# State-space layer, then routed mixture-of-experts feed-forward with residual adds

A Trainium2 kernel in raw Bass, and a series of changes to it. Each change is traced through the code, then its result is given.

The kernel runs one program per engine, and semaphores with running counts order them. A first loop over L = 16 steps normalises rows on DVE, transposes and projects them on PE in split-precision passes, and evacuates on ACT; chunk sums gather in bank67. A four-round carry scan over both batches then yields the starting states, and a second loop steps the states, applies gate and output projection, normalises again and computes router logits. SP stores the rows to scratch, and Pool gathers them by expert in tiles of 256 tokens. Per tile PE makes eight hidden chunks in bank[0] to bank[3], ACT and DVE square them, PE projects into bank67, DVE adds the residual and Pool scatters the result.

## The inputs

The reference program's inputs, by name, type and shape:

~~~text
L0_attn_x: float32 [2, 2048, 256]
L0_attn_W_in: float32 [256, 64]
L0_attn_b_in: float32 [64]
L0_attn_W_gate: float32 [256, 256]
L0_attn_b_gate: float32 [256]
L0_attn_W_out: float32 [256, 256]
L0_attn_b_out: float32 [256]
L0_attn_A: float32 [64, 64]
L0_attn_Bm: float32 [64, 64]
L0_attn_C: float32 [256, 64]
L0_attn_D: float32 [256, 64]
L0_ffn_router_w: float32 [8, 256]
L0_ffn_expert_fc: float32 [8, 256, 1024]
L0_ffn_expert_proj: float32 [8, 256, 1024]
~~~

## The kernel

This version passes the check below. Parts that the changes do not touch are left out, as marked.

~~~python
from contextlib import ExitStack
import concourse.bass as bass
from concourse import mybir
ALU = mybir.AluOpType
ACT = mybir.ActivationFunctionType
F32 = mybir.dt.float32
F32R = mybir.dt.float32r
I32 = mybir.dt.int32
U32 = mybir.dt.uint32
AX_X = mybir.AxisListType.X
P = 128
def ssm_moe_kernel(nc, x, w_in, b_in, w_gate, b_gate, w_out, b_out, a_mat, ab_t, b_mat, c_t, d_t,
                   router_t, fc, proj, out):
    NB, T, D = x.shape
    S = a_mat.shape[0]
    NE = router_t.shape[1]
    HD = fc.shape[3]
    KC = D // P
    HC = HD // P
    NJ = P
    L = T // NJ
    NR = NB * L
    NTOK = NB * T
    BC = NB * NJ
    ROW = D + 2
    TT = 2 * P
    NT = NTOK // TT + NE - 1
    NSLOT = 2 * (NT + 2)
    WC = KC * HD + HC * D
    EPS = 1e-5
    assert NB == 2 and KC == 2 and S == 64 and L == 16 and HC == 8 and NE == 8 and BC == TT
    x_rows = x.rearrange("b (j i) d -> j b i d", i=L)
    scratch = nc.dram_tensor("x1_rows", (NTOK + 1, ROW), F32, kind="Internal").ap()
    scratch_rows = scratch[0:NTOK, :].rearrange("(b j i) w -> j b i w", b=NB, i=L)
    with ExitStack() as ctx:
        def sem(name):
            return ctx.enter_context(nc.semaphore(name))
        def allocator(stack):
            def sb(name, shape, dt=F32):
                return stack.enter_context(nc.sbuf_tensor(name, shape, dt))
            return sb
# ... lines 42 to 136 left out
        bank = [ctx.enter_context(nc.psum_tensor(f"bank{n}", [P, 512], F32)) for n in range(6)]
        bank67 = ctx.enter_context(nc.psum_tensor("bank67", [P, 2, 512], F32))
# ... lines 139 to 207 left out
        QI = L // 4
        R_COUNT = 15
        NWL = 16 * 13
        HALF = WC // 2
        def wait_apart(engine, *waits):
            for s, value in waits:
                engine.wait_ge(s, value)
            engine.sem_inc(s_tick, 1)
        @block.sync
        def _(sp):
            sp.dma_start(ab_t_s[:], ab_t).then_inc(s_ab, 16)
            sp.dma_start(powers[:, L - 1, :], a_mat).then_inc(s_ab, 16)
            for q in range(4):
                for b in range(NB):
                    sp.dma_start(rows[:, b, q * QI:(q + 1) * QI, 0:D],
                                 x_rows[:, b, q * QI:(q + 1) * QI, :]).then_inc(s_x[q], 16)
            for n in range(2):
                sp.dma_start(w_in_s[:, :, n * S:(n + 1) * S],
                             w_in.rearrange("(k p) s -> p k s", p=P)).then_inc(s_wl, 16)
            sp.dma_start(w_gate_s[:], w_gate.rearrange("(k p) s -> p k s", p=P)).then_inc(s_wl, 16)
            with nc.allow_non_contiguous_dma(reason="bias vectors"):
                for n in range(2):
                    sp.dma_start(b_in_s[n * S:(n + 1) * S, :],
                                 b_in.rearrange("(p o) -> p o", o=1)).then_inc(s_wl, 16)
                sp.dma_start(b_gate_s[:], b_gate.rearrange("(k p) -> p k", p=P)).then_inc(s_wl, 16)
            sp.dma_start(c_t_s[:], c_t).then_inc(s_wl, 16)
            sp.dma_start(d_t_s[S:2 * S, :], d_t).then_inc(s_wl, 16)
            sp.dma_start(step_w[0:S, :], a_mat).then_inc(s_wl, 16)
            sp.dma_start(step_w[S:2 * S, :], b_mat).then_inc(s_wl, 16)
            sp.dma_start(w_out_s[:], w_out.rearrange("(k p) s -> p k s", p=P)).then_inc(s_wl, 16)
            sp.dma_start(router_s[:], router_t.rearrange("(k p) s -> p k s", p=P)).then_inc(s_wl, 16)
            sp.dma_start(b_out_s[:], b_out.rearrange("(o d) -> o d", o=1).to_broadcast([P, D])).then_inc(s_wl, 16)
            sp.dma_start(wraw[:, 0:KC * HD], fc[0].rearrange("p k h -> p (k h)")).then_inc(s_raw, 16)
            sp.dma_start(wraw[:, KC * HD:], proj[0].rearrange("p k d -> p (k d)")).then_inc(s_raw, 16)
            for q in range(4):
                sp.wait_ge(s_nm, (q + 1) * QI)
                sp.wait_ge(s_rc, (q + 1) * QI)
                sp.dma_start(scratch_rows[:, :, q * QI:(q + 1) * QI, :],
                             rows[:, :, q * QI:(q + 1) * QI, :]).then_inc(s_st, 16)
            with sp.Fori(0, NE - 1) as e:
                sp.wait_ge(s_wsp, e + 1)
                sp.wait_ge(s_wsd, e + 1)
                sp.dma_start(wraw[:, 0:KC * HD],
                             fc[bass.ds(e + 1, 1)].rearrange("o p k h -> p (o k h)")).then_inc(s_raw, 16)
                sp.dma_start(wraw[:, KC * HD:],
                             proj[bass.ds(e + 1, 1)].rearrange("o p k d -> p (o k d)")).then_inc(s_raw, 16)
        @block.gpsimd
        def _(pool):
            pool.memset(zero_row[:], 0.0).then_inc(s_const, 1)
            pool.memset(ones[:], 1.0).then_inc(s_const, 1)
            pool.wait_ge(s_const, 2)
            pool.dma_start(scratch[NTOK:NTOK + 1, :], zero_row[:]).then_inc(s_out, 32)
            pool.affine_select(out=ident[:], in_=ones[:], compare_op=ALU.is_equal, fill=0.0, base=0,
                               pattern=[[-1, P]], channel_multiplier=1).then_inc(s_const, 1)
            pool.wait_ge(s_const, 3)
            pool.tensor_copy(powers[:, L, :], ident[0:S, 0:S]).then_inc(s_const, 1)
            pool.memset(eps_s[:], EPS).then_inc(s_const, 1)
            pool.affine_select(out=tri[:], in_=ones[:], compare_op=ALU.is_gt, fill=0.0, base=0,
                               pattern=[[1, P]], channel_multiplier=-1).then_inc(s_const, 1)
            pool.iota(prefer[:], pattern=[[-1, NE]], base=NE, channel_multiplier=0,
                      allow_small_or_imprecise_dtypes=True).then_inc(s_const, 1)
            pool.iota(lane[:], pattern=[[1, P]], base=0, channel_multiplier=0,
                      allow_small_or_imprecise_dtypes=True).then_inc(s_const, 1)
            pool.iota(token[:], pattern=[[1, L], [T, NB]], base=-NTOK, channel_multiplier=L,
                      allow_small_or_imprecise_dtypes=True).then_inc(s_const, 1)
            pool.wait_ge(s_wl, NWL)
            pool.tensor_scalar(w_in_h[:], w_in_s[:], 1.0, 0.0, ALU.mult, ALU.add).then_inc(s_split, 1)
            pool.tensor_scalar(w_gate_h[:], w_gate_s[:], 1.0, 0.0, ALU.mult, ALU.add).then_inc(s_split, 1)
            pool.wait_ge(s_split, 2)
            pool.tensor_tensor(w_in_l[:], w_in_s[:], w_in_h[:].bitcast(F32), ALU.subtract).then_inc(s_split, 1)
            pool.tensor_tensor(w_gate_l[:], w_gate_s[:], w_gate_h[:].bitcast(F32), ALU.subtract).then_inc(s_split, 1)
            def split_weights(par, nth):
                wait_apart(pool, (s_raw, (nth + 1) * 32))
                for n in range(2):
                    c = slice(n * HALF, (n + 1) * HALF)
                    pool.tensor_scalar(wh[par][:, c], wraw[:, c], 1.0, 0.0, ALU.mult, ALU.add).then_inc(s_wsh, 1)
                pool.wait_ge(s_wsh, (nth + 1) * 2)
                c = slice(HALF, WC)
                pool.tensor_tensor(wl[par][:, c], wraw[:, c], wh[par][:, c].bitcast(F32),
                                   ALU.subtract).then_inc(s_wsp, 1)
            with pool.Fori(0, L) as i:
                pool.wait_ge(s_xn, i + 1)
                for b in range(NB):
                    row = rows[:, b, bass.ds(i, 1), 0:D].rearrange("p o d -> p (o d)")
                    last = pool.tensor_tensor(row, row, b_out_s[:], ALU.add)
                last.then_inc(s_bias, 1)
            split_weights(0, 0)
            pool.wait_ge(s_ids, 1)
            pool.wait_ge(s_st, 16 * 4)
            pool.wait_ge(s_out, 32)
            def fetch(t):
                pool.tensor_copy(id_in[:], ids[:, bass.ds(t * 2, 2)]).then_inc(s_idc, 1)
                wait_apart(pool, (s_idc, t + 1))
                for h in range(2):
                    pool.indirect_dma_start(fetched[:, h, :], None, scratch[:, :],
                                            bass.IndirectOffsetOnAxis(ap=id_in[:, h:h + 1], axis=0)) \
                        .then_inc(s_in, 16)
            def store(t):
                pool.tensor_copy(id_out[:], ids[:, bass.ds(t * 2, 2)]).then_inc(s_odc, 1)
                wait_apart(pool, (s_odc, t + 1), (s_res, t + 2))
                for h in range(2):
                    pool.indirect_dma_start(out[:, :], bass.IndirectOffsetOnAxis(ap=id_out[:, h:h + 1], axis=0),
                                            result[:, h, :], None, bounds_check=NTOK - 1, oob_is_err=False) \
                        .then_inc(s_out, 16)
            fetch(0)
            pool.wait_ge(s_xe, 1)
            fetch(1)
            def expert_tiles(e):
                first = pool.value_load(bounds[0:1, bass.ds(e, 1)], min_val=0, max_val=NT - 1)
                end = pool.value_load(bounds[0:1, bass.ds(e + 1, 1)], min_val=1, max_val=NT)
                return first, end
            def run_tiles(first, end):
                with pool.Fori(first, end) as t:
                    pool.wait_ge(s_xe, t + 2)
                    fetch(t + 2)
                    pool.wait_ge(s_out, t * 32 + 32)
                    store(t)
            with pool.Fori(0, NE // 2 - 1) as q:
                for par in range(2):
                    e = q * 2 + par
                    first, end = expert_tiles(e)
                    pool.wait_ge(s_pj, first + 1)
                    split_weights(1 - par, e + 1)
                    run_tiles(first, end)
            first, end = expert_tiles(NE - 2)
            pool.wait_ge(s_pj, first + 1)
            split_weights(1, NE - 1)
            run_tiles(first, end)
            first, end = expert_tiles(NE - 1)
            run_tiles(first, end)
            pool.wait_ge(s_out, end * 32 + 32)
        @block.scalar
        def _(act):
            def copies(n, pairs):
                act.wait_ge(s_pmm, n)
                for dst, src in pairs:
                    last = act.copy(dst, src)
                last.then_inc(s_pcp, 1)
            for n, m in enumerate((1, 2, 4, 8)):
# ... lines 347 to 349 left out
                if m == 8:
                    pairs.append((carry_w[:, 0, :], bank[5][0:S, 0:S]))
                copies(n + 1, pairs)
            copies(5, [(chunk_w[:, 0:8, :].rearrange("p k s -> p (k s)"), bank[0][0:S, :]),
                       (chunk_w[:, 8:16, :].rearrange("p k s -> p (k s)"), bank[1][0:S, :])])
            for r in range(3):
                copies(6 + 2 * r, [(carry_w[:, 3 * r + 1, :], bank[5][0:S, 0:S]),
                                   (carry_t[:, 2 * r, :], bank[2][0:S, 0:S])])
                pairs = [(carry_w[:, 3 * r + 2:3 * r + 4, :].rearrange("p k s -> p (k s)"), bank[5][0:S, 0:2 * S])]
                if r < 2:
                    pairs.append((carry_t[:, 2 * r + 1, :], bank[2][0:S, 0:S]))
                copies(7 + 2 * r, pairs)
            act.wait_ge(s_const, 5)
            act.wait_ge(s_stat, 6)
            act.activation(std[:], var[:], ACT.Sqrt, bias=eps_s[:, 0:1]).then_inc(s_std, 1)
            act.wait_ge(s_wl, NWL)
            def high1(i, par, free):
                act.wait_ge(s_xt, i + 1)
                if free:
                    act.wait_ge(s_g, i - 1)
                act.copy(xt_h[:, par, :, :].rearrange("p k c -> p (k c)"), bank[par][:, :]).then_inc(s_xth, 1)
            def block_a(i, par, free, more=True):
                act.wait_ge(s_u, i + 1)
                if free:
                    act.wait_ge(s_e, i - 1)
                act.activation(u_rows[:, par, :], bank[2][0:S, 0:BC], ACT.Identity, bias=b_in_s[0:S, 0:1])
                act.activation(hu[S:2 * S, bass.ds(i, 1), :].rearrange("p o c -> p (o c)"), bank[2][S:2 * S, 0:BC],
                               ACT.Identity, bias=b_in_s[S:2 * S, 0:1]).then_inc(s_us, 1)
                if more:
                    high1(i + 1, 1 - par, free or par == 1)
                act.wait_ge(s_g, i + 1)
                for m in range(KC):
                    last = act.activation(gate[:, m, bass.ds(i, 1), :].rearrange("p o c -> p (o c)"),
                                          bank[3 + par][:, m * BC:(m + 1) * BC], ACT.Sigmoid,
                                          bias=b_gate_s[:, m:m + 1])
                last.then_inc(s_gs, 1)
            high1(0, 0, False)
            block_a(0, 0, False)
            block_a(1, 1, False)
            with act.Fori(1, L // 2 - 1) as q:
                for par in range(2):
                    block_a(q * 2 + par, par, True)
            block_a(L - 2, 0, True)
            block_a(L - 1, 1, True, more=False)
            def block_b(i, par, upto=4 * L):
                if upto == 4 * L or upto < L - 1:
                    act.wait_ge(s_h, i + 1)
                    act.copy(hu[0:S, bass.ds(i + 1, 1), 0:NJ].rearrange("p o c -> p (o c)"),
                             bank[2][0:S, 0:NJ]).then_inc(s_hs0, 1)
                if upto == 4 * L or 1 <= upto < L + 1:
                    act.wait_ge(s_mv, i)
                    if upto >= 3:
                        act.wait_ge(s_rc, i - 2)
                    act.activation(std2[:, 1 - par, :], mv2[:, 1 - par, :, 1], ACT.Sqrt,
                                   bias=eps_s[:, 0:1]).then_inc(s_std2, 1)
                if upto == 4 * L or 3 <= upto < L + 3:
                    act.wait_ge(s_xt2, i - 2)
                    if upto >= 5:
                        act.wait_ge(s_lg, i - 4)
                    act.copy(x2t[:, 1 - par, :, :].rearrange("p k c -> p (k c)"),
                             bank[1 - par][:, :]).then_inc(s_x2s, 1)
            for i in range(6):
                block_b(i, i % 2, i)
            with act.Fori(3, L // 2 - 1) as q:
                for par in range(2):
                    block_b(q * 2 + par, par)
# ... lines 416 to 419 left out
            def high_x(t):
                act.wait_ge(s_xet, t + 1)
                act.copy(xe_h[:].rearrange("p k c -> p (k c)"), bank[4][:, :]).then_inc(s_xeh, 1)
            act.wait_ge(s_ids, 1)
            high_x(0)
            with act.Fori(0, NE) as e:
                first = act.value_load(bounds[0:1, bass.ds(e, 1)], min_val=0, max_val=NT - 1)
                end = act.value_load(bounds[0:1, bass.ds(e + 1, 1)], min_val=1, max_val=NT)
                with act.Fori(first, end) as t:
                    def square(c):
                        act.wait_ge(s_relu, t * HC + (c + 1))
                        act.activation(hid_h[:, c, :], relu_s[:, c % 4, :], ACT.Square).then_inc(s_sqh, 1)
                    for c in range(HC):
                        act.wait_ge(s_fc, t * HC + (c + 1))
                        if c >= 4:
                            act.wait_ge(s_sqs, t * HC + (c - 3))
                        else:
                            act.wait_ge(s_xel, t + 1)
                        act.activation(relu_s[:, c % 4, :], bank[c % 4][:, 0:TT], ACT.Relu).then_inc(s_relu, 1)
                        if c >= 1:
                            square(c - 1)
                    square(HC - 1)
                    high_x(t + 1)
        @block.tensor
        def _(pe):
            def three_pass(dst, lhs, rhs, start, stop):
                pe.matmul(dst, lhs[1], rhs[0], start=start, stop=False)
                pe.matmul(dst, lhs[0], rhs[1], start=False, stop=False)
                return pe.matmul(dst, lhs[0], rhs[0], start=False, stop=stop)
            def one(dst, lhs, rhs):
                return pe.matmul(dst, lhs, rhs, start=True, stop=True)
            pe.wait_ge(s_ab, 32)
            at, bt = ab_t_s[:, 0:S], ab_t_s[:, S:2 * S]
# ... lines 453 to 459 left out
            pe.wait_ge(s_pcp, 4)
            pe.wait_ge(s_const, 4)
            one(bank[0][0:S, :], bt, powers[:, 1:9, :].rearrange("p k s -> p (k s)"))
            one(bank[1][0:S, :], bt, powers[:, 9:17, :].rearrange("p k s -> p (k s)")).then_inc(s_pmm, 1)
# ... lines 464 to 477 left out
            one(bank[3][:, 0:D], ab_t_s[:], c_t_s[:]).then_inc(s_yc, 1)
            def turn(src, par, done):
                for k in range(KC):
                    for b in range(NB):
                        last = pe.transpose(bank[par][:, k * BC + b * NJ:k * BC + (b + 1) * NJ],
                                            src[:, par, b, k * P:(k + 1) * P], ident[:])
                last.then_inc(done, 1)
            def turn_a(i, par, free):
                pe.wait_ge(s_xn, i + 1)
                if free:
                    pe.wait_ge(s_xtl, i - 1)
                turn(xn, par, s_xt)
            def block_a(i, par, nth):
                pe.wait_ge(s_xtl, i + 1)
                xs = lambda k: (xt_h[:, par, k, :], xt_l[:, par, k, :])
                if nth:
                    pe.wait_ge(s_us, i)
                for k in range(KC):
                    last = three_pass(bank[2][:, 0:BC], (w_in_h[:, k, :], w_in_l[:, k, :]), xs(k), k == 0, k == KC - 1)
                last.then_inc(s_u, 1)
                if nth >= 2:
                    pe.wait_ge(s_gs, i - 1)
                for m in range(KC):
                    for k in range(KC):
                        w = (w_gate_h[:, k, m * P:(m + 1) * P], w_gate_l[:, k, m * P:(m + 1) * P])
                        last = three_pass(bank[3 + par][:, m * BC:(m + 1) * BC], w, xs(k), k == 0, k == KC - 1)
                last.then_inc(s_g, 1)
                pe.wait_ge(s_us, i + 1)
                for b in range(NB):
                    last = pe.matmul(bank67[:, b, 0:S], u_rows[:, par, b * NJ:(b + 1) * NJ],
                                     chunk_w[:, bass.ds(i, 1), :].rearrange("p o s -> p (o s)"),
                                     start=(nth == 0), stop=(nth == L - 1))
                last.then_inc(s_e, 1)
            pe.wait_ge(s_split, 4)
            pe.wait_ge(s_pcp, 11)
            turn_a(0, 0, False)
            turn_a(1, 1, False)
            pe.wait_ge(s_ycs, 2)
            block_a(0, 0, 0)
            turn_a(2, 0, True)
            block_a(1, 1, 1)
            with pe.Fori(1, L // 2 - 1) as q:
                for par in range(2):
                    i = q * 2 + par
                    turn_a(i + 1, 1 - par, True)
                    block_a(i, par, 2)
            turn_a(L - 1, 1, True)
            block_a(L - 2, 0, L - 2)
            block_a(L - 1, 1, L - 1)
            pe.wait_ge(s_ecp, 1)
            for b in range(NB):
                pe.transpose(bank[b][0:S, 0:NJ], sums_t[:, b, :], ident[:]).then_inc(s_cmm, 1)
            for r in range(4):
                terms = range(1, 4 if r < 3 else 2)
                for b in range(NB):
                    pe.wait_ge(s_ccp, r * NB + b + 1)
                    for k in terms:
                        far = k * 4 ** r
                        last = pe.matmul(bank[b][0:S, far:NJ], carry_w[:, 3 * r + k - 1, :],
                                         carry[:, r % 2, b, 0:NJ - far], start=(k == 1), stop=(k == terms[-1]))
                    last.then_inc(s_cmm, 1)
            def block_b(i, par, upto=4 * L):
                live = lambda lo, hi: upto == 4 * L or lo <= upto < hi
                if live(0, L - 1):
                    if upto == 0:
                        pe.wait_ge(s_ccp, 5 * NB)
                    else:
                        pe.wait_ge(s_hs0, i)
                        pe.wait_ge(s_hs1, i)
                    for b, dst in enumerate((bank[2][0:S, 0:NJ], bank67[0:S, 1, 0:NJ])):
                        last = one(dst, step_w[:], hu[:, bass.ds(i, 1), b * NJ:(b + 1) * NJ]
                                   .rearrange("p o c -> p (o c)"))
                    last.then_inc(s_h, 1)
                if live(0, L):
                    if upto == L - 1:
                        pe.wait_ge(s_hs0, i)
                        pe.wait_ge(s_hs1, i)
                    if upto >= 2:
                        pe.wait_ge(s_yg, i - 1)
                    for m in range(KC):
                        last = one(bank[3 + par][:, m * BC:(m + 1) * BC], ycat[:, m * P:(m + 1) * P],
                                   hu[:, bass.ds(i, 1), :].rearrange("p o c -> p (o c)"))
                    last.then_inc(s_y, 1)
                if live(1, L + 1):
                    pe.wait_ge(s_yg, i)
                    if upto >= 2:
                        pe.wait_ge(s_x1, i - 1)
                    for b in range(NB):
                        for m in range(KC):
                            last = pe.matmul(bank[5][:, b * D:(b + 1) * D], yg[:, 1 - par, m, b * NJ:(b + 1) * NJ],
                                             w_out_s[:, m, :], start=(m == 0), stop=(m == KC - 1))
                    last.then_inc(s_o, 1)
                if live(3, L + 3):
                    pe.wait_ge(s_xn2, i - 2)
                    if upto >= 5:
                        pe.wait_ge(s_x2s, i - 4)
                    turn(xn, 1 - par, s_xt2)
                if live(4, L + 4):
                    pe.wait_ge(s_x2s, i - 3)
                    for b in range(NB):
                        for k in range(KC):
                            last = pe.matmul(bank67[:, 0, bass.ds(i * (NB * NE) + (b * NE - 4 * NB * NE), NE)],
                                             x2t[:, par, k, b * NJ:(b + 1) * NJ], router_s[:, k, :],
                                             start=(k == 0), stop=(k == KC - 1))
                    last.then_inc(s_lg, 1)
# ... lines 583 to 600 left out
            def turn_x(t):
                pe.wait_ge(s_xe, t + 1)
                for k in range(KC):
                    for h in range(2):
                        last = pe.transpose(bank[4][:, k * TT + h * P:k * TT + (h + 1) * P],
                                            xe[:, h, k * P:(k + 1) * P], ident[:])
                last.then_inc(s_xet, 1)
            pe.wait_ge(s_ids, 1)
            pe.sem_inc(s_pj, 1)
            turn_x(0)
            with pe.Fori(0, NE // 2) as q:
                for par in range(2):
                    e = q * 2 + par
                    first = pe.value_load(bounds[0:1, bass.ds(e, 1)], min_val=0, max_val=NT - 1)
                    end = pe.value_load(bounds[0:1, bass.ds(e + 1, 1)], min_val=1, max_val=NT)
                    wait_apart(pe, (s_wsp, e + 1), (s_wsd, e + 1))
                    with pe.Fori(first, end) as t:
                        def hidden(c):
                            if c >= 4:
                                pe.wait_ge(s_relu, t * HC + (c - 3))
                            for k in range(KC):
                                w = slice(k * HD + c * P, k * HD + (c + 1) * P)
                                last = three_pass(bank[c % 4][:, 0:TT], (wh[par][:, w], wl[par][:, w]),
                                                  (xe_h[:, k, :], xe_l[:, k, :]), k == 0, k == KC - 1)
                            last.then_inc(s_fc, 1)
                        def project(c):
                            pe.wait_ge(s_sql, t * HC + (c + 1))
                            w = slice(KC * HD + c * D, KC * HD + (c + 1) * D)
                            for h in range(2):
                                tok = slice(h * P, (h + 1) * P)
                                last = three_pass(bank67[:, h, 0:D], (hid_h[:, c, tok], hid_l[:, c, tok]),
                                                  (wh[par][:, w], wl[par][:, w]), c == 0, c == HC - 1)
                            return last
                        pe.wait_ge(s_xel, t + 1)
                        for c in range(4):
                            hidden(c)
                        pe.wait_ge(s_res, t + 1)
                        for c in range(4):
                            project(c)
                            hidden(c + 4)
                        turn_x(t + 1)
                        for c in range(4, HC):
                            last = project(c)
                        last.then_inc(s_pj, 1)
        @block.vector
        def _(dve):
            for q in range(4):
                dve.wait_ge(s_x[q], 16 * NB)
                with dve.Fori(q * QI, (q + 1) * QI) as i:
                    for b in range(NB):
                        last = dve.bn_stats(stats[:, bass.ds(i, 1), b, :].rearrange("p o s -> p (o s)"),
                                            rows[:, b, bass.ds(i, 1), 0:D].rearrange("p o d -> p (o d)"))
                    last.then_inc(s_bn0, 1)
            dve.wait_ge(s_bn0, L)
            dve.tensor_tensor(mean_sum[:], stats[:, :, :, 1], stats[:, :, :, 4], ALU.add).then_inc(s_stat, 1)
            dve.tensor_tensor(mean_dif[:], stats[:, :, :, 1], stats[:, :, :, 4], ALU.subtract).then_inc(s_stat, 1)
            dve.tensor_tensor(var_sum[:], stats[:, :, :, 2], stats[:, :, :, 5], ALU.add).then_inc(s_stat, 1)
            dve.wait_ge(s_stat, 3)
            dve.tensor_scalar(neg_mean[:], mean_sum[:], -0.5, None, ALU.mult).then_inc(s_stat, 1)
# ... lines 660 to 662 left out
            dve.scalar_tensor_tensor(out=var[:], in0=var_sum[:], scalar=1.0 / D, in1=mean_dif[:],
                                     op0=ALU.mult, op1=ALU.add).then_inc(s_stat, 1)
            dve.wait_ge(s_std, 1)
            dve.reciprocal(rstd[:], std[:]).then_inc(s_stat, 1)
            dve.wait_ge(s_yc, 1)
            dve.tensor_copy(ycat[0:S, :], bank[3][0:S, 0:D]).then_inc(s_ycs, 1)
            dve.tensor_tensor(ycat[S:2 * S, :], bank[3][S:2 * S, 0:D], d_t_s[S:2 * S, :], ALU.add).then_inc(s_ycs, 1)
            dve.wait_ge(s_stat, 7)
            def norm1(i, par, free):
                if free:
                    dve.wait_ge(s_xt, i - 1)
                for b in range(NB):
                    last = dve.tensor_scalar(xn[:, par, b, :],
                                             rows[:, b, bass.ds(i, 1), 0:D].rearrange("p o d -> p (o d)"),
                                             neg_mean[:, bass.ds(i, 1), b], rstd[:, bass.ds(i, 1), b],
                                             ALU.add, ALU.mult)
                last.then_inc(s_xn, 1)
            def low1(i, par):
                dve.wait_ge(s_xth, i + 1)
                dve.tensor_tensor(xt_l[:, par, :, :].rearrange("p k c -> p (k c)"), bank[par][:, :],
                                  xt_h[:, par, :, :].rearrange("p k c -> p (k c)").bitcast(F32),
                                  ALU.subtract).then_inc(s_xtl, 1)
            norm1(0, 0, False)
            norm1(1, 1, False)
            low1(0, 0)
            norm1(2, 0, True)
            low1(1, 1)
            with dve.Fori(1, L // 2 - 1) as q:
                for par in range(2):
                    i = q * 2 + par
                    norm1(i + 1, 1 - par, True)
                    low1(i, par)
            norm1(L - 1, 1, True)
            low1(L - 2, 0)
            low1(L - 1, 1)
            dve.memset(hu[0:S, 0, 0:1], 0.0)
            dve.memset(hu[0:S, 0, NJ:NJ + 1], 0.0)
            dve.wait_ge(s_e, L)
            dve.tensor_copy(sums_t[:], bank67[:, :, 0:S]).then_inc(s_ecp, 1)
            for b in range(NB):
                dve.wait_ge(s_cmm, b + 1)
                dve.tensor_copy(carry[:, 0, b, :], bank[b][0:S, 0:NJ]).then_inc(s_ccp, 1)
            for r in range(4):
                for b in range(NB):
                    near = carry[:, r % 2, b, :]
                    far = 4 ** r
                    dve.wait_ge(s_ccp, r * NB + b + 1)
                    if r < 3:
                        dst = carry[:, 1 - r % 2, b, :]
                        dve.tensor_copy(dst[:, 0:far], near[:, 0:far])
                    else:
                        dst = hu[0:S, 0, b * NJ + 1:(b + 1) * NJ]
                        near = near[:, 0:NJ - 1]
                        dve.tensor_copy(dst[:, 0:far], near[:, 0:far])
                    dve.wait_ge(s_cmm, (r + 1) * NB + b + 1)
                    width = near.shape[1]
                    dve.tensor_tensor(dst[:, far:width], bank[b][0:S, far:width], near[:, far:width],
                                      ALU.add).then_inc(s_ccp, 1)
            def low_weights(par, nth):
                dve.wait_ge(s_wsh, nth * 2 + 1)
                dve.tensor_tensor(wl[par][:, 0:HALF], wraw[:, 0:HALF], wh[par][:, 0:HALF].bitcast(F32),
                                  ALU.subtract).then_inc(s_wsd, 1)
            def block_b(i, par, upto=4 * L):
                live = lambda lo, hi: upto == 4 * L or lo <= upto < hi
                if live(0, L - 1):
                    dve.wait_ge(s_h, i + 1)
                    dve.tensor_copy(hu[0:S, bass.ds(i + 1, 1), NJ:BC].rearrange("p o c -> p (o c)"),
                                    bank67[0:S, 1, 0:NJ]).then_inc(s_hs1, 1)
                if live(0, L):
                    dve.wait_ge(s_y, i + 1)
                    if upto >= 2:
                        dve.wait_ge(s_o, i - 1)
                    dve.tensor_tensor(yg[:, par, :, :], bank[3 + par][:, :].rearrange("p (m c) -> p m c", m=KC),
                                      gate[:, :, bass.ds(i, 1), :].rearrange("p m o c -> p m (o c)"),
                                      ALU.mult).then_inc(s_yg, 1)
                if live(2, L + 2):
                    dve.wait_ge(s_std2, i - 1)
                    dve.reciprocal(rows[:, :, bass.ds(i - 2, 1), D + 1].rearrange("p b o -> p (b o)"),
                                   std2[:, par, :]).then_inc(s_rc, 1)
                    dve.wait_ge(s_rc, i - 1)
                    if upto >= 4:
                        dve.wait_ge(s_xt2, i - 3)
                    for b in range(NB):
                        row = rows[:, b, bass.ds(i - 2, 1), :].rearrange("p o w -> p (o w)")
                        last = dve.tensor_scalar(xn[:, par, b, :], row[:, 0:D], row[:, D:D + 1],
                                                 row[:, D + 1:D + 2], ALU.add, ALU.mult)
                    last.then_inc(s_xn2, 1)
                if live(1, L + 1):
                    dve.wait_ge(s_o, i)
                    dve.wait_ge(s_bias, i)
                    x1 = rows[:, :, bass.ds(i - 1, 1), 0:D].rearrange("p b o d -> p b (o d)")
                    dve.tensor_tensor(x1, bank[5][:, :].rearrange("p (b d) -> p b d", b=NB), x1,
                                      ALU.add).then_inc(s_x1, 1)
                    wait_apart(dve, (s_x1, i))
                    for b in range(NB):
                        last = dve.bn_stats(stats2[:, 1 - par, b, :],
                                            rows[:, b, bass.ds(i - 1, 1), 0:D].rearrange("p o d -> p (o d)"))
                    last.then_inc(s_bn, 1)
                    wait_apart(dve, (s_bn, i))
                    for b in range(NB):
                        last = dve.bn_aggr(mv2[:, 1 - par, b, :], stats2[:, 1 - par, b, :])
                    last.then_inc(s_mv, 1)
                    dve.wait_ge(s_mv, i)
                    dve.tensor_scalar(rows[:, :, bass.ds(i - 1, 1), D].rearrange("p b o -> p (b o)"),
                                      mv2[:, 1 - par, :, 0], -1.0, None, ALU.mult).then_inc(s_nm, 1)
# ... lines 768 to 777 left out
            def link(ins):
                chain[0] += 1
                ins.then_inc(s_rt, 1)
                dve.wait_ge(s_rt, chain[0])
            def over_e(v):
                return v.unsqueeze(2).to_broadcast([P, NR, NE])
            def over_r(v):
                return v.unsqueeze(1).to_broadcast([P, NR, NE])
            dve.wait_ge(s_lg, L)
            dve.wait_ge(s_const, 9)
            logits = bank67[:, 0, 0:NR * NE].rearrange("p (r e) -> p r e", e=NE)
            link(dve.tensor_reduce(rmax[:], logits, AX_X, ALU.max))
# ... lines 790 to 838 left out
            dve.wait_ge(s_slot, 1)
            dve.tensor_scalar(ids[:], bank[2][:, 0:NSLOT], float(NTOK), None, ALU.add).then_inc(s_ids, 1)
            def prepare(t):
                dve.wait_ge(s_in, t * 32 + 32)
                dve.tensor_copy(kept[:, bass.ds(t % 2, 1), :, :].rearrange("p o h d -> p (o h) d"),
                                fetched[:, :, 0:D])
                for h in range(2):
                    last = dve.tensor_scalar(xe[:, h, :], fetched[:, h, 0:D], fetched[:, h, D:D + 1],
                                             fetched[:, h, D + 1:D + 2], ALU.add, ALU.mult)
                last.then_inc(s_xe, 1)
            def low_x(t):
                dve.wait_ge(s_xeh, t + 1)
                dve.tensor_tensor(xe_l[:].rearrange("p k c -> p (k c)"), bank[4][:, :],
                                  xe_h[:].rearrange("p k c -> p (k c)").bitcast(F32), ALU.subtract).then_inc(s_xel, 1)
            def expert_bounds(e):
                return (dve.value_load(bounds[0:1, bass.ds(e, 1)], min_val=0, max_val=NT - 1),
                        dve.value_load(bounds[0:1, bass.ds(e + 1, 1)], min_val=1, max_val=NT))
            def run_tiles(first, end):
                with dve.Fori(first, end) as t:
                    def low_square(c):
                        dve.wait_ge(s_sqs, t * HC + (c + 1))
                        dve.wait_ge(s_sqh, t * HC + (c + 1))
                        dve.tensor_tensor(hid_l[:, c, :], sq_s[:, c % 4, :], hid_h[:, c, :].bitcast(F32),
                                          ALU.subtract).then_inc(s_sql, 1)
                    for c in range(HC):
                        dve.wait_ge(s_relu, t * HC + (c + 1))
                        dve.wait_ge(*((s_sql, t * HC + (c - 3)) if c >= 4 else (s_xel, t + 1)))
                        dve.tensor_tensor(sq_s[:, c % 4, :], relu_s[:, c % 4, :], relu_s[:, c % 4, :],
                                          ALU.mult).then_inc(s_sqs, 1)
                        if c >= 1:
                            low_square(c - 1)
                        if c == 4:
                            dve.wait_ge(s_xet, t + 1)
                            prepare(t + 1)
                    low_square(HC - 1)
                    low_x(t + 1)
                    dve.wait_ge(s_pj, t + 2)
                    dve.wait_ge(s_out, t * 32 + 32)
                    dve.tensor_tensor(result, bank67[:, :, 0:D],
                                      kept[:, bass.ds(t % 2, 1), :, :].rearrange("p o h d -> p (o h) d"),
                                      ALU.add).then_inc(s_res, 1)
            dve.wait_ge(s_ids, 1)
            dve.sem_inc(s_res, 1)
            prepare(0)
            low_x(0)
            with dve.Fori(0, NE // 2 - 1) as q:
                for par in range(2):
                    e = q * 2 + par
                    first, end = expert_bounds(e)
                    low_weights(1 - par, e + 1)
                    run_tiles(first, end)
            first, end = expert_bounds(NE - 2)
            low_weights(1, NE - 1)
            run_tiles(first, end)
            first, end = expert_bounds(NE - 1)
            run_tiles(first, end)
def kernel(**inputs):
    import numpy as _np
    import concourse.bacc as _bacc
    from concourse import mybir as _mybir
    from concourse.bass_utils import run_bass_kernel_spmd as _run
    g = {k: _np.asarray(v) for k, v in inputs.items()}
    fc = g["L0_ffn_expert_fc"]
# ... lines 902 to 922 left out
    for name, a in lay.items():
        a = _np.ascontiguousarray(a)
        arrays[f"{name}_dram"] = a
        args.append(nc.dram_tensor(f"{name}_dram", a.shape, _mybir.dt.from_np(a.dtype), kind="ExternalInput").ap())
    nb, t, d = lay["x_in"].shape
    args.append(nc.dram_tensor("out_dram", (nb * t, d), _mybir.dt.float32, kind="ExternalOutput").ap())
# ... lines 929 to 932 left out
~~~

## The check

Each version is built for the chip and then run in the instruction-level simulator with its race detector on. The run must end, and the outputs must be finite and agree with the reference within bounds. A version can fail by a data race (a PSUM bank conflict among them), a semaphore race, a deadlock, NaN or inf, wrong values, a read of memory that it has not written, or a refusal by the build. The simulator fills memory that was never written with NaN and refuses most reads of bytes that still belong to an earlier tile.

## Change 1, to the kernel above

~~~diff
--- before.py
+++ after.py
@@ -363,34 +363,28 @@
             act.wait_ge(s_stat, 6)
             act.activation(std[:], var[:], ACT.Sqrt, bias=eps_s[:, 0:1]).then_inc(s_std, 1)
             act.wait_ge(s_wl, NWL)
-            def high1(i, par, free):
+            def block_a(i, par, free):
                 act.wait_ge(s_xt, i + 1)
                 if free:
                     act.wait_ge(s_g, i - 1)
                 act.copy(xt_h[:, par, :, :].rearrange("p k c -> p (k c)"), bank[par][:, :]).then_inc(s_xth, 1)
-            def block_a(i, par, free, more=True):
                 act.wait_ge(s_u, i + 1)
                 if free:
                     act.wait_ge(s_e, i - 1)
                 act.activation(u_rows[:, par, :], bank[2][0:S, 0:BC], ACT.Identity, bias=b_in_s[0:S, 0:1])
                 act.activation(hu[S:2 * S, bass.ds(i, 1), :].rearrange("p o c -> p (o c)"), bank[2][S:2 * S, 0:BC],
                                ACT.Identity, bias=b_in_s[S:2 * S, 0:1]).then_inc(s_us, 1)
-                if more:
-                    high1(i + 1, 1 - par, free or par == 1)
                 act.wait_ge(s_g, i + 1)
                 for m in range(KC):
                     last = act.activation(gate[:, m, bass.ds(i, 1), :].rearrange("p o c -> p (o c)"),
                                           bank[3 + par][:, m * BC:(m + 1) * BC], ACT.Sigmoid,
                                           bias=b_gate_s[:, m:m + 1])
                 last.then_inc(s_gs, 1)
-            high1(0, 0, False)
             block_a(0, 0, False)
             block_a(1, 1, False)
-            with act.Fori(1, L // 2 - 1) as q:
+            with act.Fori(1, L // 2) as q:
                 for par in range(2):
                     block_a(q * 2 + par, par, True)
-            block_a(L - 2, 0, True)
-            block_a(L - 1, 1, True, more=False)
             def block_b(i, par, upto=4 * L):
                 if upto == 4 * L or upto < L - 1:
                     act.wait_ge(s_h, i + 1)
@@ -526,21 +520,25 @@
             block_a(L - 1, 1, L - 1)
             pe.wait_ge(s_ecp, 1)
             for b in range(NB):
-                pe.transpose(bank[b][0:S, 0:NJ], sums_t[:, b, :], ident[:]).then_inc(s_cmm, 1)
+                last = pe.transpose(bank[0][0:S, b * NJ:(b + 1) * NJ], sums_t[:, b, :], ident[:])
+            last.then_inc(s_cmm, 1)
             for r in range(4):
+                pe.wait_ge(s_ccp, r + 1)
+                dst = bank[1 - r % 2][0:S, 0:BC]
+                pe.matmul(dst, ident[0:S, 0:S], carry[:, r % 2, :, :].rearrange("p b j -> p (b j)"),
+                          start=True, stop=False)
+                dst = dst.rearrange("p (b j) -> p b j", b=NB)
                 terms = range(1, 4 if r < 3 else 2)
-                for b in range(NB):
-                    pe.wait_ge(s_ccp, r * NB + b + 1)
-                    for k in terms:
-                        far = k * 4 ** r
-                        last = pe.matmul(bank[b][0:S, far:NJ], carry_w[:, 3 * r + k - 1, :],
-                                         carry[:, r % 2, b, 0:NJ - far], start=(k == 1), stop=(k == terms[-1]))
-                    last.then_inc(s_cmm, 1)
+                for k in terms:
+                    far = k * 4 ** r
+                    last = pe.matmul(dst[:, :, far:], carry_w[:, 3 * r + k - 1, :],
+                                     carry[:, r % 2, :, 0:NJ - far], start=False, stop=(k == terms[-1]))
+                last.then_inc(s_cmm, 1)
             def block_b(i, par, upto=4 * L):
                 live = lambda lo, hi: upto == 4 * L or lo <= upto < hi
                 if live(0, L - 1):
                     if upto == 0:
-                        pe.wait_ge(s_ccp, 5 * NB)
+                        pe.wait_ge(s_ccp, 5)
                     else:
                         pe.wait_ge(s_hs0, i)
                         pe.wait_ge(s_hs1, i)
@@ -699,25 +697,15 @@
             dve.memset(hu[0:S, 0, NJ:NJ + 1], 0.0)
             dve.wait_ge(s_e, L)
             dve.tensor_copy(sums_t[:], bank67[:, :, 0:S]).then_inc(s_ecp, 1)
-            for b in range(NB):
-                dve.wait_ge(s_cmm, b + 1)
-                dve.tensor_copy(carry[:, 0, b, :], bank[b][0:S, 0:NJ]).then_inc(s_ccp, 1)
+            dve.wait_ge(s_cmm, 1)
+            dve.tensor_copy(carry[:, 0, :, :].rearrange("p b j -> p (b j)"), bank[0][0:S, 0:BC]).then_inc(s_ccp, 1)
             for r in range(4):
-                for b in range(NB):
-                    near = carry[:, r % 2, b, :]
-                    far = 4 ** r
-                    dve.wait_ge(s_ccp, r * NB + b + 1)
-                    if r < 3:
-                        dst = carry[:, 1 - r % 2, b, :]
-                        dve.tensor_copy(dst[:, 0:far], near[:, 0:far])
-                    else:
-                        dst = hu[0:S, 0, b * NJ + 1:(b + 1) * NJ]
-                        near = near[:, 0:NJ - 1]
-                        dve.tensor_copy(dst[:, 0:far], near[:, 0:far])
-                    dve.wait_ge(s_cmm, (r + 1) * NB + b + 1)
-                    width = near.shape[1]
-                    dve.tensor_tensor(dst[:, far:width], bank[b][0:S, far:width], near[:, far:width],
-                                      ALU.add).then_inc(s_ccp, 1)
+                dve.wait_ge(s_cmm, r + 2)
+                src = bank[1 - r % 2][0:S, 0:BC]
+                if r < 3:
+                    dve.tensor_copy(carry[:, 1 - r % 2, :, :].rearrange("p b j -> p (b j)"), src).then_inc(s_ccp, 1)
+            dve.tensor_copy(hu[0:S, 0, :].rearrange("p (b j) -> p b j", b=NB)[:, :, 1:NJ],
+                            src.rearrange("p (b j) -> p b j", b=NB)[:, :, 0:NJ - 1]).then_inc(s_ccp, 1)
             def low_weights(par, nth):
                 dve.wait_ge(s_wsh, nth * 2 + 1)
                 dve.tensor_tensor(wl[par][:, 0:HALF], wraw[:, 0:HALF], wh[par][:, 0:HALF].bitcast(F32),
~~~

The change folds ACT's high1 copy into block_a, dropping its early issue, and runs each carry round for both batches in one accumulation group that adds the old carry through ident. Two things are to be checked: whether s_cmm and s_ccp order every reuse of bank[0], bank[1] and the carry halves, and whether block_a's new order leaves no circular wait among ACT, PE and DVE.

PE transposes both batches into columns 0 to 255 of `bank[0]`, making `s_cmm` 1; DVE copies them to carry half 0, making `s_ccp` 1. Round r waits for `s_ccp` r + 1, writes `bank[1 - r % 2]` and leaves `s_cmm` at r + 2, which DVE awaits before filling half 1 - r % 2 or, for r = 3, hu. So round 1 rewrites bank[0] after count 1 showed it copied, and DVE rewrites half 0 after count 2 ended round 0. The Trainium skill, "TensorE: Matmul & The Clock Gate", has matmuls end in program order, so `last` covers its group. The hu copy makes `s_ccp` 5, as block_b requires.

ACT's copy in block i needs `s_xt` i + 1 from turn_a(i), which PE issues before its block_a(i - 1). turn_a(i) needs norm1(i) and low1(i - 2); those need turn_a(i - 2) and ACT's copy i - 2. PE's block_a(i) then needs low1(i), `s_us` i and `s_gs` i - 1, and raises `s_u` and `s_g` before `pe.wait_ge(s_us, i + 1)`. Every wait points to an earlier block or step, so no circle closes.

Verdict: it passes the check.

Result: the version passed the check.

## Change 2, on top of change 1

~~~diff
--- before.py
+++ after.py
@@ -632,7 +632,7 @@
                         pe.wait_ge(s_xel, t + 1)
                         for c in range(4):
                             hidden(c)
-                        pe.wait_ge(s_res, t + 1)
+                        pe.wait_ge(s_res, t)
                         for c in range(4):
                             project(c)
                             hidden(c + 4)
@@ -850,7 +850,7 @@
                                           ALU.subtract).then_inc(s_sql, 1)
                     for c in range(HC):
                         dve.wait_ge(s_relu, t * HC + (c + 1))
-                        dve.wait_ge(*((s_sql, t * HC + (c - 3)) if c >= 4 else (s_xel, t + 1)))
+                        dve.wait_ge(s_sql, t * HC + max(c - 3, 0))
                         dve.tensor_tensor(sq_s[:, c % 4, :], relu_s[:, c % 4, :], relu_s[:, c % 4, :],
                                           ALU.mult).then_inc(s_sqs, 1)
                         if c >= 1:
~~~

The change lowers PE's s_res wait before project by one and makes DVE's first four squares of a tile wait on s_sql instead of s_xel. Two things are to be checked: whether DVE's add into result has read bank67 for tile t - 1 before project(0) of tile t writes it, and whether low_square has read each sq_s slot before the next tile's squares overwrite it.

`dve.sem_inc(s_res, 1)` starts s_res at 1 and each add raises it by one, so `pe.wait_ge(s_res, t)` shows only the add of tile t - 2. project(0) also waits for `s_sql` at 8t + 1, raised by low_square(0) of tile t. On DVE the add of tile t - 1 is followed by the squares for c = 0 and c = 1 and then low_square(0), which itself waits for the first of them through `s_sqs` 8t + 1. The Trainium skill, "PSUM — Partial Sum Buffer", calls VectorE's queue a strict FIFO and has an engine instruction's increment fire on its completion, so the count of a square queued behind the add covers the add too. The add is therefore finished with bank67 before low_square(0), and project(0) writes after it.

The squares for c = 0 to 3 overwrite `sq_s[:, c, :]`, last read by low_square(c + 4) of tile t - 1. That read brings `s_sql` to 8(t - 1) + c + 5, at most 8t. The new wait `t * HC + max(c - 3, 0)` equals 8t for these c, so all four reads are covered. For c = 4 to 7 the threshold 8t + c - 3 is as in the version it starts from, and at t = 0 the wait is for zero.

Verdict: it passes the check.

Result: the version passed the check.

## Change 3, to the kernel above

~~~diff
--- before.py
+++ after.py
@@ -706,7 +706,6 @@
                 for b in range(NB):
                     near = carry[:, r % 2, b, :]
                     far = 4 ** r
-                    dve.wait_ge(s_ccp, r * NB + b + 1)
                     if r < 3:
                         dst = carry[:, 1 - r % 2, b, :]
                         dve.tensor_copy(dst[:, 0:far], near[:, 0:far])
~~~

The change removes DVE's wait on s_ccp at the head of each carry step, ahead of the tensor_copy of near[:, 0:far]. Two things are to be checked: whether the earlier DVE write of near has completed before that tensor_copy reads it, and whether the remaining s_cmm wait covers the read of near by the tensor_tensor that follows.

DVE fills half 0 with two copies: b = 0 writes `carry[:, 0, b, :]` and brings `s_ccp` to 1, then b = 1 brings it to 2. The next DVE instruction, at r = 0 and b = 0, is `dve.tensor_copy(dst[:, 0:far], near[:, 0:far])`, reading column 0 of the b = 0 half. Nothing before it now waits for `s_ccp`. The last waits passed are for `s_cmm` 1 and 2, raised by PE transposes whose latest wait was for `s_ecp`, set before the first carry copy. No semaphore orders the write of near before this read, so it is a data race.

The tensor_tensor waits for `s_cmm` 3 at this step. PE raises that count after matmuls behind `pe.wait_ge(s_ccp, r * NB + b + 1)`, here 1, so its own read of near is covered. That wait stands after the tensor_copy and cannot help it.

On a chip the b = 1 copy lies between write and read, and the Trainium skill, "VectorE: DVE Perf Modes", measures that one intervening op removes the stale read; the breach is of the simulator's rule.

Verdict: it fails with a data race.

Result: the version failed with a data race.

~~~text
RaceCondition: Single-core race (core 0)
READ(carry) without proper synchronization with prior op WRITE(carry) which is DVE instruction #93, but this READ is only synchronized with DVE instructions through #92.
Prior Instruction I-2115 : DVE TensorCopy wait:S[s_cmm]>=1 out=[dt.float32@carry_set:[[512, 64], [1, 128]]] in=[dt.float32@bank0_set:[[512, 64], [1, 128]]]  update:S[s_ccp]++1
Current Instruction I-2118 : DVE TensorCopy out=[dt.float32@carry_set+256:[[512, 64], [1, 1]]] in=[dt.float32@carry_set:[[512, 64], [1, 1]]] 
~~~

## Change 4, to the kernel above

~~~diff
--- before.py
+++ after.py
@@ -526,16 +526,20 @@
             block_a(L - 1, 1, L - 1)
             pe.wait_ge(s_ecp, 1)
             for b in range(NB):
-                pe.transpose(bank[b][0:S, 0:NJ], sums_t[:, b, :], ident[:]).then_inc(s_cmm, 1)
+                last = pe.transpose(bank[0][0:S, b * NJ:(b + 1) * NJ], sums_t[:, b, :], ident[:])
+            last.then_inc(s_cmm, 1)
             for r in range(4):
+                pe.wait_ge(s_ccp, r + 1)
+                dst = bank[1 - r % 2][0:S, 0:BC]
+                pe.matmul(dst, ident[0:S, 0:S], carry[:, r % 2, :, :].rearrange("p b j -> p (b j)"),
+                          start=True, stop=False)
+                dst = dst.rearrange("p (b j) -> p b j", b=NB)
                 terms = range(1, 4 if r < 3 else 2)
-                for b in range(NB):
-                    pe.wait_ge(s_ccp, r * NB + b + 1)
-                    for k in terms:
-                        far = k * 4 ** r
-                        last = pe.matmul(bank[b][0:S, far:NJ], carry_w[:, 3 * r + k - 1, :],
-                                         carry[:, r % 2, b, 0:NJ - far], start=(k == 1), stop=(k == terms[-1]))
-                    last.then_inc(s_cmm, 1)
+                for k in terms:
+                    far = k * 4 ** r
+                    last = pe.matmul(dst[:, :, far:], carry_w[:, 3 * r + k - 1, :],
+                                     carry[:, r % 2, :, 0:NJ - far], start=False, stop=(k == terms[-1]))
+                last.then_inc(s_cmm, 1)
             def block_b(i, par, upto=4 * L):
                 live = lambda lo, hi: upto == 4 * L or lo <= upto < hi
                 if live(0, L - 1):
~~~

The change makes PE transpose both batches into bank[0] and run each carry round as one group over both batches with an ident term, leaving DVE's code as it was. Two things are to be checked: whether PE's increments of s_cmm reach every count that DVE waits for, and whether both batches of carry[:, 0, :, :] are written before PE's first round reads them.

PE now raises `s_cmm` once after the two transposes and once per round, 1 + 4 = 5 in this section. DVE still waits for `b + 1` and then `(r + 1) * NB + b + 1`, which reaches 4 * 2 + 1 + 1 = 10 at r = 3, b = 1. The counts fall five short, so DVE would park inside the rounds.

An earlier fault is met first. DVE's copy for b = 0 waits for `s_cmm` 1, which the transposes supply; it writes `carry[:, 0, 0, :]` and brings `s_ccp` to 1. Its copy for b = 1 waits for `s_cmm` 2. PE's round 0 waits for `s_ccp` r + 1 = 1, which the b = 0 copy alone satisfies. Its first matmul then streams `carry[:, r % 2, :, :]`, 256 columns covering both batches.

The second count of `s_cmm` comes from the last matmul of that same round. The write of `carry[:, 0, 1, :]` therefore stands behind the matmul that needs it, and 128 of the 256 columns are read before being written.

Verdict: it reads memory that it has not written, or goes out of bounds.

Result: the version read memory that it had not written, or went out of bounds.

~~~text
RuntimeError: Attempt to read data for sbuf tensor carry (id: 80) accessed memory that's partially uninitialized
~~~

## Change 5, on top of change 2

~~~diff
--- before.py
+++ after.py
@@ -239,6 +239,8 @@
             sp.dma_start(b_out_s[:], b_out.rearrange("(o d) -> o d", o=1).to_broadcast([P, D])).then_inc(s_wl, 16)
             sp.dma_start(wraw[:, 0:KC * HD], fc[0].rearrange("p k h -> p (k h)")).then_inc(s_raw, 16)
             sp.dma_start(wraw[:, KC * HD:], proj[0].rearrange("p k d -> p (k d)")).then_inc(s_raw, 16)
+            sp.wait_ge(s_const, 1)
+            sp.dma_start(scratch[NTOK:NTOK + 1, :], zero_row[:]).then_inc(s_st, 16)
             for q in range(4):
                 sp.wait_ge(s_nm, (q + 1) * QI)
                 sp.wait_ge(s_rc, (q + 1) * QI)
@@ -256,7 +258,6 @@
             pool.memset(zero_row[:], 0.0).then_inc(s_const, 1)
             pool.memset(ones[:], 1.0).then_inc(s_const, 1)
             pool.wait_ge(s_const, 2)
-            pool.dma_start(scratch[NTOK:NTOK + 1, :], zero_row[:]).then_inc(s_out, 32)
             pool.affine_select(out=ident[:], in_=ones[:], compare_op=ALU.is_equal, fill=0.0, base=0,
                                pattern=[[-1, P]], channel_multiplier=1).then_inc(s_const, 1)
             pool.wait_ge(s_const, 3)
@@ -293,8 +294,7 @@
                 last.then_inc(s_bias, 1)
             split_weights(0, 0)
             pool.wait_ge(s_ids, 1)
-            pool.wait_ge(s_st, 16 * 4)
-            pool.wait_ge(s_out, 32)
+            pool.wait_ge(s_st, 16 * 5)
             def fetch(t):
                 pool.tensor_copy(id_in[:], ids[:, bass.ds(t * 2, 2)]).then_inc(s_idc, 1)
                 wait_apart(pool, (s_idc, t + 1))
@@ -304,7 +304,7 @@
                         .then_inc(s_in, 16)
             def store(t):
                 pool.tensor_copy(id_out[:], ids[:, bass.ds(t * 2, 2)]).then_inc(s_odc, 1)
-                wait_apart(pool, (s_odc, t + 1), (s_res, t + 2))
+                wait_apart(pool, (s_odc, t + 1), (s_res, t + 1))
                 for h in range(2):
                     pool.indirect_dma_start(out[:, :], bass.IndirectOffsetOnAxis(ap=id_out[:, h:h + 1], axis=0),
                                             result[:, h, :], None, bounds_check=NTOK - 1, oob_is_err=False) \
@@ -320,22 +320,22 @@
                 with pool.Fori(first, end) as t:
                     pool.wait_ge(s_xe, t + 2)
                     fetch(t + 2)
-                    pool.wait_ge(s_out, t * 32 + 32)
+                    pool.wait_ge(s_out, t * 32)
                     store(t)
             with pool.Fori(0, NE // 2 - 1) as q:
                 for par in range(2):
                     e = q * 2 + par
                     first, end = expert_tiles(e)
-                    pool.wait_ge(s_pj, first + 1)
+                    pool.wait_ge(s_pj, first)
                     split_weights(1 - par, e + 1)
                     run_tiles(first, end)
             first, end = expert_tiles(NE - 2)
-            pool.wait_ge(s_pj, first + 1)
+            pool.wait_ge(s_pj, first)
             split_weights(1, NE - 1)
             run_tiles(first, end)
             first, end = expert_tiles(NE - 1)
             run_tiles(first, end)
-            pool.wait_ge(s_out, end * 32 + 32)
+            pool.wait_ge(s_out, end * 32)
         @block.scalar
         def _(act):
             def copies(n, pairs):
@@ -428,7 +428,7 @@
                         if c >= 4:
                             act.wait_ge(s_sqs, t * HC + (c - 3))
                         else:
-                            act.wait_ge(s_xel, t + 1)
+                            act.wait_ge(s_res, t)
                         act.activation(relu_s[:, c % 4, :], bank[c % 4][:, 0:TT], ACT.Relu).then_inc(s_relu, 1)
                         if c >= 1:
                             square(c - 1)
@@ -604,7 +604,6 @@
                                             xe[:, h, k * P:(k + 1) * P], ident[:])
                 last.then_inc(s_xet, 1)
             pe.wait_ge(s_ids, 1)
-            pe.sem_inc(s_pj, 1)
             turn_x(0)
             with pe.Fori(0, NE // 2) as q:
                 for par in range(2):
@@ -860,13 +859,12 @@
                             prepare(t + 1)
                     low_square(HC - 1)
                     low_x(t + 1)
-                    dve.wait_ge(s_pj, t + 2)
-                    dve.wait_ge(s_out, t * 32 + 32)
+                    dve.wait_ge(s_pj, t + 1)
+                    dve.wait_ge(s_out, t * 32)
                     dve.tensor_tensor(result, bank67[:, :, 0:D],
                                       kept[:, bass.ds(t % 2, 1), :, :].rearrange("p o h d -> p (o h) d"),
                                       ALU.add).then_inc(s_res, 1)
             dve.wait_ge(s_ids, 1)
-            dve.sem_inc(s_res, 1)
             prepare(0)
             low_x(0)
             with dve.Fori(0, NE // 2 - 1) as q:
~~~

The change moves the zero_row store to SP under s_st, drops the initial increments of s_out, s_pj and s_res, lowers most thresholds to match, and makes ACT's first four Relus wait on s_res. Two things are to be checked: whether every remaining wait on s_res, s_pj and s_out names the intended tile, and whether s_res at t protects relu_s from early reuse without a circular wait.

With the starting increments gone, tile t leaves `s_pj` and `s_res` at t + 1 and `s_out` at 32(t + 1). DVE's add waits for `s_pj` t + 1, the projection of its own tile, and `s_out` 32t, the stores up to t - 1. `store(t)` waits for `s_res` t + 1, the add of tile t. PE's unchanged `pe.wait_ge(s_res, t)` now names the add of tile t - 1. Pool's `s_pj` at `first` shows that the previous expert's tiles have left the weights it overwrites. The zero row counts in `s_st`, where 80 is all five stores.

ACT's Relus for c = 0 to 3 reuse slots read at c + 4 of tile t - 1 by DVE's squares and ACT's own. The add of tile t - 1 follows `s_pj` t, hence `s_sql` 8t, hence `s_sqs` and `s_sqh` 8t, so `s_res` t covers both readers. That add needs nothing from ACT later than `high_x(t)`, which stands ahead of these Relus. From Pool it needs store(t - 2) and any weight split up to tile t - 1, whose `s_pj` wait names no tile after t - 2. No circle closes, and at t = 0 the wait is for zero.

Verdict: it passes the check.

Result: the version passed the check.
